# A change to a kernel

A Trainium2 kernel in raw Bass. Each change is traced through the code before it is run; then its result is given, and at the end why.

## The inputs

From the reference program:

~~~python
kernel_name = 'mk_seq_postln_d1_jaxref_r8_fe4c9a'
~~~

The reference program's inputs, by name, type and shape:

~~~text
L0_attn_X: float32 [32, 256, 128]
L0_attn_Wq: float32 [2, 8, 128, 16]
L0_attn_Wk: float32 [2, 8, 128, 16]
L0_attn_Wv: float32 [2, 8, 128, 16]
L0_attn_W_G: float32 [2, 128, 128]
L0_attn_W_O: float32 [2, 128, 128]
L0_attn_gn_w: float32 [2, 128]
L0_attn_gn_b: float32 [2, 128]
L0_attn_ln1_w: float32 [2, 128]
L0_attn_ln1_b: float32 [2, 128]
L0_attn_ln2_w: float32 [2, 128]
L0_attn_ln2_b: float32 [2, 128]
L0_attn_ffn_w1: float32 [2, 128, 512]
L0_attn_ffn_b1: float32 [2, 512]
L0_attn_ffn_w2: float32 [2, 512, 128]
L0_attn_ffn_b2: float32 [2, 128]
L0_ffn_ln_g: float32 [128]
L0_ffn_ln_b: float32 [128]
L0_ffn_wq: float32 [128, 128]
L0_ffn_wk: float32 [128, 128]
L0_ffn_wv: float32 [128, 128]
L0_ffn_wo: float32 [128, 128]
L0_ffn_gate_w: float32 [8, 128]
L0_ffn_w1: float32 [8, 128, 512]
L0_ffn_b1: float32 [8, 512]
L0_ffn_w2: float32 [8, 512, 128]
L0_ffn_b2: float32 [8, 128]
~~~

## The kernel

This version passes the check below. Parts that the changes do not touch are left out, as marked.

~~~python
from contextlib import ExitStack
import concourse.bass as bass
from concourse import mybir
F32 = mybir.dt.float32
BF16 = mybir.dt.bfloat16
ALU = mybir.AluOpType
ACT = mybir.ActivationFunctionType
AX = mybir.AxisListType
P = 128
D = 128
FFN = 512
NF = FFN // P
LAYERS = 2
SEQS, L = 32, 256
UNIT = 512
NC = UNIT // P
SPU = UNIT // L
UNITS = SEQS // SPU
TURNS = UNITS // 2
EPS = 1e-5
PARTS = 3
Q_PART = (0, 0, 1, 1, 0, 2)
K_PART = (0, 1, 0, 1, 2, 0)
TERMS = len(Q_PART)
RH, RE = 8, 16
RROWS = TERMS * RE
HEADS = SPU * RH
STACK_DMAS = 2 * TERMS
AH, AE = 32, 4
QUADS = 4
TILES = AH // QUADS
SLOT = 8
EXPERTS = 8
VW = 2 * AE
def flat(t):
    return t.rearrange("p a b -> p (a b)")
def layer_norm_stats(nc, dve, src, bn, mv, halves_done, halves_seen, done, count):
    for c in range(NC):
        last = nc.vector.bn_stats(bn[:, c], src[:, c])
    last.then_inc(halves_done, 1)
    dve.wait_ge(halves_done, count)
    dve.sem_inc(halves_seen, 1)
    for c in range(NC):
        last = nc.vector.bn_aggr(mv[:, c], bn[:, c])
    last.then_inc(done, 1)
# ... lines 46 to 50 left out
def normalise(nc, dve, src, dst, mv, rstd, rstd_done, count, done):
    dve.wait_ge(rstd_done, count)
    for c in range(NC):
        last = nc.vector.tensor_scalar(dst[:, c], src[:, c], mv[:, c, 0:1], rstd[:, c:c + 1],
                                       ALU.subtract, ALU.mult)
    last.then_inc(done, 1)
def retention_block(nc, bank, x1_all, X, Wq, Wk, Wv, W_G, W_O, gn_w, gn_b, ln1_w, ln1_b, ln2_w, ln2_b,
                    ffn_w1, ffn_b1, ffn_w2, ffn_b2, c_xpos, c_mask, c_ident):
    x_units = X.rearrange("(n s) (h p) d -> p n (s h) d", s=SPU, p=P)
    with ExitStack() as ctx:
        def sb(name, shape, dt=F32):
            return ctx.enter_context(nc.sbuf_tensor(name, shape, dt))
        def two(name, shape, dt=F32):
            return [sb(f"{name}{u}", shape, dt) for u in range(2)]
        used = []
        def sem(name):
            used.append(nc.alloc_semaphore(name))
            return used[-1]
        def sems(names):
            return [[sem(f"{n}_{u}") for u in range(2)] for n in names.split()]
# ... lines 71 to 99 left out
        part = two("part", [P, 2, PARTS, UNIT], BF16)
# ... lines 101 to 107 left out
        PB = 4
        prob = [[sb(f"prob{u}{i}", [P, 3, P]) for i in range(PB)] for u in range(2)]
# ... lines 110 to 124 left out
        part_done = [sems(f"{q}_part0 {q}_part1 {q}_part2") for q in "qk"]
        part_left = sems("q_left k_left")
        stacked, = sems("stacked")
        v_ready, tanh_done, gate_done, gates_done = sems("v_ready tanh_done gate_done gates_done")
# ... lines 129 to 136 left out
        def B(u, i):
            return bank[4 * u + i]
        def norm_count(it, l, second=0):
            return it * (2 * LAYERS + 1) + (2 * l + second + 1)
        def chunk(t, c):
            return t[:, c * P:(c + 1) * P]
        F_BANK = (2, 3, 0, 1)
        S_BANK = (3, 0)
# ... lines 145 to 204 left out
            def times_v(u, n, j):
                s, h = j // RH, j % RH
                pair, odd = h // 2, h % 2
                pe.wait_ge(s_masked[u], (n - 1) * HEADS + (j + 1))
                o = B(u, 1)[32 * pair:32 * pair + 32, s * L:(s + 1) * L]
                p = prob[u][j % PB]
                nc.tensor.matmul(o, v_pad[u][:, 2 * s, h], flat(p[:, 0:2]),
                                 start=(odd == 0), stop=False, skip_group_check=True)
                nc.tensor.matmul(o[:, P:L], v_pad[u][:, 2 * s + 1, h], p[:, 2],
                                 start=False, stop=(odd == 1), skip_group_check=True
                                 ).then_inc(pv_mm[u], 1)
# ... lines 216 to 473 left out
                for u in range(2):
                    normalise(nc, dve, resb[u], xh[u], mv[u], rstd[u], n_root[u], norm_count(it, LAYERS), x1_ready[u])
    return used
def attention_block(nc, bank, x1_all, out, ln_g, ln_b, wq, wk, wv, wo, w1, b1, w2, b2, c_ident):
    out_units = out.rearrange("(n s) (h p) d -> p n (s h) d", s=SPU, p=P)
    SLOTS = 2 * SPU * TILES
    FIRST, LEAD = 6, 10
    FILLS = 4
    PAIR_TILES = SPU * TILES
    QROWS = AE * TERMS * QUADS
    LN_AT, TURN_AT, Q_AT, K_AT, V_AT, PARTS_AT = (3, 18), (5, 20), (6, 21), (7, 22), (11, 27), (10, 26)
    O_AT, OT_AT, F1_AT, F2_AT = (13, 29), (14, 30), (15, 31), (16, 31)
    MAX_AT = {0: 1, 8: 2, 16: 3, 24: 4}
    ATT_AT = {3: 0, 11: 1, 19: 2, 27: 3}
    with ExitStack() as ctx:
        def sb(name, shape, dt=F32):
            return ctx.enter_context(nc.sbuf_tensor(name, shape, dt))
        def two(name, shape, dt=F32):
            return [sb(f"{name}{u}", shape, dt) for u in range(2)]
        sem = nc.alloc_semaphore
# ... lines 494 to 507 left out
        hT = sb("a_hT", [P, UNIT])
        left = sb("left", [P, UNIT])
        part = sb("a_part", [P, 2, PARTS, UNIT], BF16)
        q_bd = two("q_bd", [P, TILES, QUADS, UNIT], BF16)
        k_dense = two("k_dense", [P, TILES, UNIT], BF16)
        v_ones = two("v_ones", [P, NC, AH, VW])
        mx = two("mx", [P, 2, TILES, QUADS])
        m_neg, m_left = sb("m_neg", [P, 2, QUADS, TILES]), sb("m_left", [P, 2, QUADS, TILES])
        m_part = sb("m_part", [P, 2, P], BF16)
        mT = sb("mT", [P, L], BF16)
        prob = two("a_prob", [P, 2, QUADS, L])
        pv_s = sb("pv_s", [P, TILES, L])
        att_n, att_d = sb("att_n", [P, UNIT]), sb("att_d", [P, UNIT])
        att_r, att = sb("att_r", [P, UNIT]), sb("att", [P, UNIT])
        x_res, x_b2 = sb("x_res", [P, NC, D]), sb("x_b2", [P, NC, D])
        o_s, oT = sb("o_s", [P, NC, D]), sb("oT", [P, UNIT])
        hidden = sb("a_hidden", [P, NF, UNIT])
        y_s, y_out = sb("y_s", [P, NC, D]), sb("y_out", [P, NC, D])
        bn2, mv2, var2, rstd2 = (sb("a_bn2", [P, NC, 6]), sb("a_mv2", [P, NC, 2]), sb("a_var2", [P, NC]),
                                 sb("a_rstd2", [P, NC]))
        loaded, ready_dve, ready_pool = sem("a_loaded"), sem("a_ready_dve"), sem("a_ready_pool")
        x_ln_in, n_half, n_seen, n_stat, n_var, n_root, xh_done = map(sem, (
            "x_ln_in", "an_half", "an_seen", "an_stat", "an_var", "an_root", "xh_done"))
        x_turn, hT_done = sem("x_turn"), sem("hT_done")
        qk_mm = [sem("aq_mm"), sem("ak_mm")]
        part_done = [[sem(f"a{q}_part{i}") for i in range(PARTS)] for q in "qk"]
        part_left = [sem("aq_left"), sem("ak_left")]
        parts_free, stacked = sem("parts_free"), sem("a_stacked")
        v_mm, v_ready = sem("av_mm"), sem("av_ready")
        a_mm, a_max, b_mm, b_exp, pv_mm, pv_out, pv_moved = map(sem, (
            "a_mm", "a_max", "b_mm", "b_exp", "apv_mm", "pv_out", "pv_moved"))
        m_neg_done, m_part0, m_left_done, m_part1, m_part2, m_turn, mT_done, m_in = map(sem, (
            "m_neg_done", "m_part0", "m_left_done", "m_part1", "m_part2", "m_turn", "mT_done", "m_in"))
        sums_inv, att_done, o_mm, x_res_in, o_done, o_turn, oT_done = map(sem, (
            "sums_inv", "att_done", "ao_mm", "x_res_in", "o_done", "o_turn", "oT_done"))
        w_in, f1_mm, gelu, f2_mm, x_b2_done, y_sum = map(sem, (
            "w_in", "af1_mm", "a_gelu", "af2_mm", "x_b2_done", "y_sum"))
        n2_half, n2_seen, n2_stat, n2_var, n2_root, y_ready, stored, sp_seen = map(sem, (
            "n2_half", "n2_seen", "n2_stat", "n2_var", "n2_root", "y_ready", "stored", "sp_seen"))
        W_DMAS = 4
        def wait(eng, s, n):
            if not isinstance(n, int) or n > 0:
                eng.wait_ge(s, n)
        def chunk(t, c):
            return t[:, c * P:(c + 1) * P]
        def where(T):
            return (T // PAIR_TILES) % 2, (T // TILES) % SPU, T % TILES
        A_BANK = bank[0:2]
        B_BANK = bank[2:5]
        PV_BANK, PREP, TAIL = bank[5], bank[6], bank[7]
        loads = [(ident[:], c_ident), (wqk_raw[:, 0], wq), (wqk_raw[:, 1], wk), (wv_s[:], wv),
# ... lines 559 to 567 left out
        def _(sp):
# ... lines 569 to 571 left out
            def load_x_ln(p):
                p, n = sp.snap(p), sp.snap(p * 1)
                wait(sp, xh_done, n)
                sp.dma_start(x_ln[:].unsqueeze(1), x1_all[:, bass.ds(p, 1)]).then_inc(x_ln_in, 16)
            def load_x_res(p):
                p, n = sp.snap(p), sp.snap(p * 1)
                wait(sp, o_done, n)
                sp.sem_inc(sp_seen, 1)
                wait(sp, x_b2_done, n)
                sp.dma_start(x_res[:].unsqueeze(1), x1_all[:, bass.ds(p, 1)]).then_inc(x_res_in, 16)
            def load_expert(p, e, u):
                e = sp.snap(e)
                if u == 1 or not isinstance(p, int):
                    wait(sp, f2_mm, p - 1)
                    sp.sem_inc(sp_seen, 1)
                    wait(sp, x_b2_done, p - 1)
                    sp.sem_inc(sp_seen, 1)
                with nc.allow_non_contiguous_dma("bias by feature"):
                    sp.dma_start(w1_s[u][:].unsqueeze(1), w1.rearrange("e p n -> p e n")[:, bass.ds(e, 1)]
                                 ).then_inc(w_in, 16)
                    sp.dma_start(w2_s[u][:].unsqueeze(1), w2.rearrange("e (f p) n -> p e f n", p=P)[:, bass.ds(e, 1)]
                                 ).then_inc(w_in, 16)
                    sp.dma_start(b1_s[u][:].unsqueeze(1), b1.rearrange("e (f p) -> p e f", p=P)[:, bass.ds(e, 1)]
                                 ).then_inc(w_in, 16)
                    sp.dma_start(b2_s[u][:], b2[bass.ds(e, 1)].to_broadcast([P, D])).then_inc(w_in, 16)
            def spread_parts(p, u):
                n = p + 1
                wait(sp, b_mm, (p - 1) * (PAIR_TILES * FILLS))
                sp.sem_inc(parts_free, 1)
                for i, parts in ((1, K_PART), (0, Q_PART)):
                    for c in sorted(range(TERMS), key=lambda c: parts[c]):
                        wait(sp, part_done[i][parts[c]], n)
                        if i == 1:
                            sp.dma_start(k_dense[u][c:QROWS:TERMS], part[:, 1, parts[c]]).then_inc(stacked, 16)
                        else:
                            for j in range(QUADS):
                                r = QROWS // QUADS
                                sp.dma_start(q_bd[u][r * j + c:r * (j + 1):TERMS, :, j],
                                             part[32 * j:32 * (j + 1), 0, parts[c]]).then_inc(stacked, 16)
            def spread_max(h, u, s):
                wait(sp, mT_done, h + 1)
                sp.sem_inc(sp_seen, 1)
                for j in range(QUADS):
                    sp.dma_start(q_bd[u][QROWS + PARTS * j:QROWS + PARTS * (j + 1), :, j, s * L:(s + 1) * L],
                                 mT[j * PARTS * TILES:(j + 1) * PARTS * TILES]).then_inc(m_in, 16)
            def collect(h, s):
                wait(sp, att_done, h if s == 0 else h - 1)
                sp.sem_inc(sp_seen, 1)
                wait(sp, pv_out, (h + 1) * (TILES // 2))
                for j in range(QUADS):
                    for k, dst in enumerate((att_n, att_d)):
                        sp.dma_start(dst[32 * j:32 * (j + 1), s * L:(s + 1) * L],
                                     pv_s[32 * j + AE * k:32 * j + AE * (k + 1)]).then_inc(pv_moved, 16)
            def store(p):
                p, n = sp.snap(p), sp.snap(p + 1)
                wait(sp, y_ready, n)
                sp.dma_start(out_units[:, bass.ds(p, 1)], y_out[:].unsqueeze(1)).then_inc(stored, 16)
            def slots(it, last):
                for k in range(SLOTS):
                    if k in MAX_AT and not (last and MAX_AT[k] > 3):
                        g = MAX_AT[k]
                        spread_max(it * 4 + g, (g // 2) % 2, g % 2)
                    if k in ATT_AT:
                        collect(it * 4 + ATT_AT[k], ATT_AT[k] % 2)
                    if k == 1 and not last:
                        load_x_ln(it * 2 + 2)
                    if k == 16 and not last:
                        load_x_ln(it * 2 + 3)
                    if k == 4:
                        load_x_res(it * 2)
                    if k == 20:
                        load_x_res(it * 2 + 1)
                    if k == 4:
                        load_expert(it * 2 + 1, (it * 2 + 1) % EXPERTS, 1)
                    if k == 24 and not last:
                        load_expert(it * 2 + 2, (it * 2 + 2) % EXPERTS, 0)
                    for u in range(2):
                        if k == PARTS_AT[u] and not last:
                            spread_parts(it * 2 + 2 + u, u)
                    if k == F2_AT[0] + 3:
                        store(it * 2)
                    if k == SLOTS - 1:
                        store(it * 2 + 1)
            load_x_ln(0)
            load_expert(0, 0, 0)
            spread_parts(0, 0)
            load_x_ln(1)
            spread_parts(1, 1)
            spread_max(0, 0, 0)
            with sp.Fori(0, TURNS - 1) as it:
                slots(it, False)
            slots(TURNS - 1, True)
            sp.wait_ge(stored, 16 * UNITS)
        @block.tensor
        def _(pe):
# ... lines 667 to 669 left out
            def prep_turn(p):
                wait(pe, xh_done, p + 1)
                wait(pe, v_ready, p)
                wait(pe, mT_done, 1 if isinstance(p, int) and p == 2 else 0)
                for c in range(NC):
                    t = nc.tensor.transpose(chunk(PREP, c), xh[:, c], ident[:])
                t.then_inc(x_turn, 1)
            def prep_qk(p, i):
                wait(pe, hT_done, p + 1)
                if i == 1:
                    wait(pe, part_left[0], p + 1)
                nc.tensor.matmul(PREP[:], wqk_p[:, i].rearrange("p j d t -> p (j d t)"), hT[:], start=True, stop=True
                                 ).then_inc(qk_mm[i], 1)
            def prep_v(p):
                wait(pe, part_left[1], p + 1)
                for c in range(NC):
                    t = nc.tensor.matmul(chunk(PREP, c), chunk(hT, c), wv_s[:], start=True, stop=True)
                t.then_inc(v_mm, 1)
            def turn_max(h):
                wait(pe, m_part2, h + 1)
                for q in range(2):
                    t = nc.tensor.matmul(chunk(PREP, q), m_part[:, q], ident_bf[:], start=True, stop=True)
                t.then_inc(m_turn, 1)
            def a_fill(it, a, f):
                u, s, t = where(a)
                n = (it * SLOTS + a) * FILLS + f
                if f == 0 and t == 0 and s == 0:
                    wait(pe, stacked, (it * 2 + (a // PAIR_TILES + 1)) * (16 * TERMS * (1 + QUADS)))
                wait(pe, a_max, n - 1)
                for i in range(2):
                    j = 2 * (f % 2) + i
                    q0 = s * L + (f // 2) * P
                    m = nc.tensor.matmul(A_BANK[f % 2][:, i * L:(i + 1) * L], q_bd[u][0:QROWS, t, j, q0:q0 + P],
                                         k_dense[u][0:QROWS, t, s * L:(s + 1) * L], start=True, stop=True)
                m.then_inc(a_mm, 1)
            def b_fill(it, T, f):
                u, s, t = where(T)
                n = T * FILLS + f
                if f == 0 and t == 0:
                    wait(pe, m_in, (it * 4 + (T // TILES + 1)) * (16 * QUADS))
                prev = n - 2 if n >= FIRST * FILLS + 3 else min(n, FIRST * FILLS)
                if n < 24:
                    prev = n - 2
                wait(pe, b_exp, it * (SLOTS * FILLS) + prev)
                j, k0 = 2 * (f % 2), s * L + (f // 2) * P
                nc.tensor.matmul(B_BANK[n % 3][:], k_dense[u][:, t, k0:k0 + P],
                                 q_bd[u][:, t, j:j + 2, s * L:(s + 1) * L], start=True, stop=True).then_inc(b_mm, 1)
            def times_v(it, T):
                u, s, t = where(T)
                n = it * SLOTS + T
# ... lines 720 to 736 left out
            def turn_o(p):
                wait(pe, o_done, p + 1)
                for c in range(NC):
                    t = nc.tensor.transpose(chunk(TAIL, c), o_s[:, c], ident[:])
                t.then_inc(o_turn, 1)
            def expert_in(p, u, f, bank_read, n_read):
                if f == 0:
                    wait(pe, w_in, (p + 1) * (16 * W_DMAS))
                    wait(pe, bank_read, n_read)
                wait(pe, oT_done, p + 1)
                if f >= 2:
                    wait(pe, gelu, p * NF + (f - 1))
                nc.tensor.matmul((PREP, TAIL)[f % 2][:], w1_s[u][:, f * P:(f + 1) * P], oT[:], start=True, stop=True
                                 ).then_inc(f1_mm, 1)
# ... lines 751 to 757 left out
            def slots(it, last):
                for k in range(SLOTS):
                    T, a = FIRST + k, FIRST + LEAD + k
                    for f in range(FILLS):
                        for u in range(2):
                            p = it * 2 + 2 + u
                            if f == 0 and not last:
                                if k == TURN_AT[u]:
                                    wait(pe, mT_done, it * 4 + (2, 4)[u])
                                    if u == 1:
                                        wait(pe, gelu, it * (2 * NF) + 3)
                                    prep_turn(p)
                                if k == Q_AT[u]:
                                    prep_qk(p, 0)
                                if k == K_AT[u]:
                                    prep_qk(p, 1)
                                if k == V_AT[u]:
                                    wait(pe, mT_done, it * 4 + (3, 5)[u])
                                    prep_v(p)
                            p = it * 2 + u
                            if f == 0 and k == O_AT[u]:
                                project(p)
                            if f == 0 and k == OT_AT[u]:
                                turn_o(p)
                            if k == F1_AT[u]:
                                if last:
                                    expert_in(p, u, f, mT_done, it * 4 + (3, 4)[u])
                                else:
                                    expert_in(p, u, f, v_ready, it * 2 + 3 + u)
                        if f == 0 and k in MAX_AT and not (last and MAX_AT[k] > 3):
                            if k == 0:
                                wait(pe, gelu, it * (2 * NF))
                                wait(pe, mT_done, it * 4 + 1)
                            if k == 8 and not last:
                                wait(pe, part_left[1], it * 2 + 3)
                            if k == 16:
                                wait(pe, gelu, it * (2 * NF) + 3)
                            if k == 24:
                                wait(pe, part_left[1], it * 2 + 4)
                            turn_max(it * 4 + MAX_AT[k])
                        if not (last and T >= SLOTS):
                            b_fill(it, T, f)
                        if not (last and a >= SLOTS):
                            a_fill(it, a, f)
                        if f == 1 and not (last and T > SLOTS):
                            times_v(it, T - 1)
                    for u in range(2):
                        if k == F2_AT[u]:
                            expert_out(it * 2 + u, u)
# ... lines 807 to 809 left out
                prep_qk(p, 1)
                prep_v(p)
            for T in range(-LEAD, FIRST):
                if T + LEAD == TILES:
                    wait(pe, v_ready, 2)
                    turn_max(0)
                for f in range(FILLS):
                    if T >= 0:
                        b_fill(0, T, f)
# ... lines 819 to 825 left out
        def _(act):
# ... lines 827 to 832 left out
                                     ).then_inc(hT_done, 1)
            def first_part(p, i):
                if i == 0:
                    wait(act, stacked, p * (16 * TERMS * (1 + QUADS)))
                wait(act, qk_mm[i], p + 1)
                nc.scalar.activation(part[:, i, 0], PREP[:], ACT.Copy).then_inc(part_done[i][0], 1)
            def second_part(p, i):
                wait(act, part_left[i], p + 1)
                nc.scalar.activation(part[:, i, 1], left[:], ACT.Copy).then_inc(part_done[i][1], 1)
            def keep_v(p, u):
                wait(act, v_mm, p + 1)
                wait(act, pv_mm, (p - 1) * PAIR_TILES)
                nc.scalar.activation(v_ones[u][:, :, :, 0:AE], PREP[:].rearrange("p (c h d) -> p c h d", c=NC, d=AE),
                                     ACT.Copy).then_inc(v_ready, 1)
            def keep_max(h):
                wait(act, m_in, h * (16 * QUADS))
                wait(act, m_turn, h + 1)
                nc.scalar.activation(mT[:], PREP[:, 0:L], ACT.Copy).then_inc(mT_done, 1)
            def exp(it, T, f):
                n = T * FILLS + f
                wait(act, b_mm, it * (SLOTS * FILLS) + (n + 1))
                if f == 0:
                    wait(act, pv_mm, it * SLOTS + (T - 1))
                j = 2 * (f % 2)
                nc.scalar.activation(prob[T % 2][:, f // 2, j:j + 2].rearrange("p j q -> p (j q)"), B_BANK[n % 3][:],
                                     ACT.Exp, scale=AE ** -0.5).then_inc(b_exp, 1)
            def keep_pv(it, T):
                t = T % TILES
                if t == 1:
                    wait(act, pv_moved, (it * 4 + T // TILES) * (16 * 2 * QUADS))
                wait(act, pv_mm, it * SLOTS + (T + 1))
                nc.scalar.activation(pv_s[:, t - 1:t + 1].rearrange("p t q -> p (t q)"), PV_BANK[:], ACT.Copy
                                     ).then_inc(pv_out, 1)
            def keep_oT(p):
                wait(act, o_turn, p + 1)
                wait(act, f1_mm, p * NF)
                nc.scalar.activation(oT[:], TAIL[:], ACT.Copy).then_inc(oT_done, 1)
# ... lines 870 to 875 left out
            def slots(it, last):
                for k in range(SLOTS):
                    T = FIRST + k
                    for u in range(2):
                        p = it * 2 + 2 + u
                        if not last:
                            if k == TURN_AT[u]:
                                scale_hT(p)
                            for i, at in enumerate((Q_AT, K_AT)):
                                if k == at[u]:
                                    first_part(p, i)
                            if k == V_AT[u]:
                                keep_v(p, u)
                        if k == OT_AT[u]:
                            keep_oT(it * 2 + u)
                        if k == F1_AT[u]:
                            gelus(it * 2 + u, u)
                    if k in MAX_AT and not (last and MAX_AT[k] > 3):
                        keep_max(it * 4 + MAX_AT[k])
                    for f in range(FILLS):
                        if not (last and T >= SLOTS):
                            exp(it, T, f)
                        if f == 1:
                            for u in range(2):
                                for i, at in enumerate((Q_AT, K_AT)):
                                    if k == at[u] and not last:
                                        second_part(it * 2 + 2 + u, i)
                        if f == 2 and T % 2 == 0 and not (last and T > SLOTS):
                            keep_pv(it, T - 1)
# ... lines 905 to 908 left out
                    second_part(p, i)
                keep_v(p, p)
            for T in range(-LEAD, FIRST):
                if T + LEAD == TILES:
                    keep_max(0)
                for f in range(FILLS):
                    if T >= 0:
                        exp(0, T, f)
# ... lines 917 to 922 left out
        def _(pool):
# ... lines 924 to 932 left out
            def norm_root(p):
                inverse_root(nc, pool, mv, var, rstd, eps, minus_half, n_stat, n_var, n_root, p + 1)
            def third_part(p, i):
                wait(pool, part_done[i][1], p + 1)
                nc.gpsimd.tensor_tensor(part[:, i, 2], left[:], part[:, i, 1], ALU.subtract
                                        ).then_inc(part_done[i][2], 1)
            def split_max(h, par):
                def parts(c):
                    return m_part[:, :, 0:PARTS * QUADS * TILES].rearrange(
                        "p q (j c t) -> p q j c t", j=QUADS, c=PARTS)[:, :, :, c]
                src = mx[par][:].rearrange("p q t j -> p q j t")
                wait(pool, a_max, (h + 1) * (TILES * FILLS))
                nc.gpsimd.tensor_tensor(m_neg[:], src, minus_one[:], ALU.mult).then_inc(m_neg_done, 1)
                wait(pool, m_turn, h)
                nc.gpsimd.tensor_tensor(parts(0), src, minus_one[:], ALU.mult).then_inc(m_part0, 1)
                wait(pool, m_neg_done, h + 1)
                wait(pool, m_part0, h + 1)
                nc.gpsimd.tensor_tensor(m_left[:], m_neg[:], parts(0), ALU.subtract).then_inc(m_left_done, 1)
                wait(pool, m_left_done, h + 1)
                nc.gpsimd.tensor_tensor(parts(1), m_left[:], zero[:], ALU.add).then_inc(m_part1, 1)
                wait(pool, m_part1, h + 1)
                nc.gpsimd.tensor_tensor(parts(2), m_left[:], parts(1), ALU.subtract).then_inc(m_part2, 1)
# ... lines 955 to 962 left out
            def slots(it, last):
                for k in range(SLOTS):
                    if k in MAX_AT and not (last and MAX_AT[k] > 3):
                        split_max(it * 4 + MAX_AT[k], MAX_AT[k] % 2)
                    for u in range(2):
                        if not last:
                            p = it * 2 + 2 + u
                            if k == LN_AT[u]:
                                norm_root(p)
                            for i, at in enumerate((Q_AT, K_AT)):
                                if k == at[u]:
                                    third_part(p, i)
                        if k == O_AT[u] - 1:
                            add_b2(it * 2 + u, u)
                        if k == F2_AT[u]:
                            out_root(it * 2 + u)
            for p in range(2):
                norm_root(p)
                for i in range(2):
                    third_part(p, i)
            split_max(0, 0)
            with pool.Fori(0, TURNS - 1) as it:
                slots(it, False)
            slots(TURNS - 1, True)
        @block.vector
        def _(dve):
# ... lines 989 to 999 left out
            def norm_stats(p):
                wait(dve, x_ln_in, (p + 1) * 16)
                layer_norm_stats(nc, dve, x_ln, bn, mv, n_half, n_seen, n_stat, p + 1)
            def norm_apply(p):
                wait(dve, x_turn, p)
                normalise(nc, dve, x_ln, xh, mv, rstd, n_root, p + 1, xh_done)
            def take_first_part(p, i):
                if i == 0:
                    wait(dve, part_done[1][2], p)
                else:
                    wait(dve, part_done[0][2], p + 1)
                wait(dve, part_done[i][0], p + 1)
                nc.vector.tensor_tensor(left[:], PREP[:], part[:, i, 0], ALU.subtract).then_inc(part_left[i], 1)
            def maxima(it, a, f):
                u, s, t = where(a)
                n = (it * SLOTS + a) * FILLS + f
                if t == 0 and f == 0:
                    wait(dve, m_left_done, it * 4 + (a // TILES - 1))
                wait(dve, a_mm, n + 1)
                q, j = f // 2, 2 * (f % 2)
                nc.vector.tensor_reduce(mx[s][:, q, t, j:j + 2], A_BANK[f % 2][:].rearrange("p (j k) -> p j k", j=2),
                                        AX.X, ALU.max).then_inc(a_max, 1)
            def attend_half(it, g):
                s, h, p = g % 2, it * 4 + g, it * 2 + g // 2
                c = slice(s * L, (s + 1) * L)
                wait(dve, pv_moved, (h + 1) * (16 * 2 * QUADS))
                nc.vector.reciprocal(att_r[:, c], att_d[:, c]).then_inc(sums_inv, 1)
                wait(dve, sums_inv, h + 1)
                wait(dve, o_mm, p)
                nc.vector.tensor_tensor(att[:, c], att_n[:, c], att_r[:, c], ALU.mult).then_inc(att_done, 1)
            def add_residual(p):
                wait(dve, o_mm, p + 1)
                wait(dve, x_res_in, (p + 1) * 16)
                wait(dve, o_turn, p)
                nc.vector.tensor_tensor(flat(o_s), TAIL[:], flat(x_res), ALU.add).then_inc(o_done, 1)
            def add_expert(p):
                wait(dve, f2_mm, p + 1)
                wait(dve, x_b2_done, p + 1)
                wait(dve, y_ready, p)
                nc.vector.tensor_tensor(flat(y_s), TAIL[:], flat(x_b2), ALU.add).then_inc(y_sum, 1)
                wait(dve, y_sum, p + 1)
                layer_norm_stats(nc, dve, y_s, bn2, mv2, n2_half, n2_seen, n2_stat, p + 1)
            def finish(p):
                wait(dve, stored, p * 16)
                normalise(nc, dve, y_s, y_out, mv2, rstd2, n2_root, p + 1, y_ready)
            def slots(it, last):
                for k in range(SLOTS):
                    a = FIRST + LEAD + k
                    for f in range(FILLS):
                        if not (last and a >= SLOTS):
                            maxima(it, a, f)
                        for u in range(2):
                            p = it * 2 + 2 + u
                            if not last:
                                if (k, f) == (LN_AT[u], 0):
                                    norm_stats(p)
                                if (k, f) == (LN_AT[u] + 1, 0):
                                    norm_apply(p)
                                for i, at in enumerate((Q_AT, K_AT)):
                                    if (k, f) == (at[u], 1):
                                        take_first_part(p, i)
                            p = it * 2 + u
                            if (k, f) == (O_AT[u], 1):
                                add_residual(p)
                            if (k, f) == (F2_AT[u], 3):
                                add_expert(p)
                            if k == F2_AT[u] + (1 - u) and f == 3:
                                finish(p)
                        if f == 3 and k in ATT_AT:
                            g = ATT_AT[k]
                            attend_half(it, g)
# ... lines 1071 to 1081 left out
def build(nc, out, attn_in, ffn_in, c_xpos, c_mask, c_ident):
    with ExitStack() as ctx:
        bank = [ctx.enter_context(nc.psum_tensor(f"bank{i}", [P, 512], F32)) for i in range(8)]
        x1_all = ctx.enter_context(nc.sbuf_tensor("x1_all", [P, UNITS, NC, D], F32))
        used = retention_block(nc, bank, x1_all, *attn_in, c_xpos, c_mask, c_ident)
        nc.clear_and_free_semaphores(used)
        nc.all_engine_barrier()
        attention_block(nc, bank, x1_all, out, *ffn_in, c_ident)
def constants():
    import numpy as np
    pos = np.arange(L, dtype=np.float32)
# ... lines 1093 to 1108 left out
_A = ["X", "Wq", "Wk", "Wv", "W_G", "W_O", "gn_w", "gn_b", "ln1_w", "ln1_b", "ln2_w", "ln2_b",
      "ffn_w1", "ffn_b1", "ffn_w2", "ffn_b2"]
_F = ["ln_g", "ln_b", "wq", "wk", "wv", "wo", "w1", "b1", "w2", "b2"]
def kernel(**inputs):
# ... lines 1113 to 1120 left out
    for k, v in arrays.items():
        args[k] = nc.dram_tensor(k, v.shape, mybir.dt.from_np(v.dtype), kind="ExternalInput").ap()
    out = nc.dram_tensor("out_0_dram", (SEQS, L, D), F32, kind="ExternalOutput").ap()
# ... lines 1124 to 1128 left out
~~~

## The check

Each version is built for the chip and then run in the instruction-level simulator with its race detector on. The run must end, and the outputs must be finite and agree with the reference within bounds. A version can fail by a data race, a semaphore race, a deadlock, NaN or inf, wrong values, a read of memory that it has not written, or a refusal by the build. The simulator fills memory that was never written with NaN and refuses most reads of bytes that still belong to an earlier tile.

## Change 1, to the kernel above

~~~diff
--- before.py
+++ after.py
@@ -19,8 +19,8 @@
 TURNS = UNITS // 2
 EPS = 1e-5
 PARTS = 3
-Q_PART = (0, 0, 1, 1, 0, 2)
-K_PART = (0, 1, 0, 1, 2, 0)
+Q_PART = (0, 0, 0, 1, 1, 2)
+K_PART = (0, 1, 2, 0, 1, 0)
 TERMS = len(Q_PART)
 RH, RE = 8, 16
 RROWS = TERMS * RE
@@ -474,17 +474,18 @@
                 for u in range(2):
                     normalise(nc, dve, resb[u], xh[u], mv[u], rstd[u], n_root[u], norm_count(it, LAYERS), x1_ready[u])
     return used
-def attention_block(nc, bank, x1_all, out, ln_g, ln_b, wq, wk, wv, wo, w1, b1, w2, b2, c_ident):
+def attention_block(nc, bank, x1_all, terms, out, ln_g, ln_b, wq, wk, wv, wo, w1, b1, w2, b2, c_ident):
     out_units = out.rearrange("(n s) (h p) d -> p n (s h) d", s=SPU, p=P)
     SLOTS = 2 * SPU * TILES
-    FIRST, LEAD = 6, 10
+    FIRST, LEAD = 10, 10
     FILLS = 4
     PAIR_TILES = SPU * TILES
     QROWS = AE * TERMS * QUADS
-    LN_AT, TURN_AT, Q_AT, K_AT, V_AT, PARTS_AT = (3, 18), (5, 20), (6, 21), (7, 22), (11, 27), (10, 26)
-    O_AT, OT_AT, F1_AT, F2_AT = (13, 29), (14, 30), (15, 31), (16, 31)
-    MAX_AT = {0: 1, 8: 2, 16: 3, 24: 4}
-    ATT_AT = {3: 0, 11: 1, 19: 2, 27: 3}
+    LN_AT, TURN_AT, Q_AT, K_AT, V_AT, PARTS_AT = (2, 17), (3, 19), (5, 21), (6, 22), (8, 24), (7, 23)
+    O_AT, OT_AT, F1_AT, F2_AT = (10, 26), (11, 27), (13, 29), (14, 30)
+    MAX_AT = {4: 2, 12: 3, 20: 4, 28: 5}
+    ATT_AT = {0: 0, 7: 1, 15: 2, 23: 3}
+    SPREAD_WRITES, SPREAD_READS = 6, 2 * QUADS
     with ExitStack() as ctx:
         def sb(name, shape, dt=F32):
             return ctx.enter_context(nc.sbuf_tensor(name, shape, dt))
@@ -508,7 +509,7 @@
         hT = sb("a_hT", [P, UNIT])
         left = sb("left", [P, UNIT])
         part = sb("a_part", [P, 2, PARTS, UNIT], BF16)
-        q_bd = two("q_bd", [P, TILES, QUADS, UNIT], BF16)
+        q_bd = two("q_bd", [P, QUADS, TILES, UNIT], BF16)
         k_dense = two("k_dense", [P, TILES, UNIT], BF16)
         v_ones = two("v_ones", [P, NC, AH, VW])
         mx = two("mx", [P, 2, TILES, QUADS])
@@ -516,13 +517,13 @@
         m_part = sb("m_part", [P, 2, P], BF16)
         mT = sb("mT", [P, L], BF16)
         prob = two("a_prob", [P, 2, QUADS, L])
-        pv_s = sb("pv_s", [P, TILES, L])
+        pv_s = two("pv_s", [P, TILES, L])
         att_n, att_d = sb("att_n", [P, UNIT]), sb("att_d", [P, UNIT])
-        att_r, att = sb("att_r", [P, UNIT]), sb("att", [P, UNIT])
+        att = sb("att", [P, UNIT])
         x_res, x_b2 = sb("x_res", [P, NC, D]), sb("x_b2", [P, NC, D])
         o_s, oT = sb("o_s", [P, NC, D]), sb("oT", [P, UNIT])
         hidden = sb("a_hidden", [P, NF, UNIT])
-        y_s, y_out = sb("y_s", [P, NC, D]), sb("y_out", [P, NC, D])
+        y_s = sb("y_s", [P, NC, D])
         bn2, mv2, var2, rstd2 = (sb("a_bn2", [P, NC, 6]), sb("a_mv2", [P, NC, 2]), sb("a_var2", [P, NC]),
                                  sb("a_rstd2", [P, NC]))
         loaded, ready_dve, ready_pool = sem("a_loaded"), sem("a_ready_dve"), sem("a_ready_pool")
@@ -532,7 +533,7 @@
         qk_mm = [sem("aq_mm"), sem("ak_mm")]
         part_done = [[sem(f"a{q}_part{i}") for i in range(PARTS)] for q in "qk"]
         part_left = [sem("aq_left"), sem("ak_left")]
-        parts_free, stacked = sem("parts_free"), sem("a_stacked")
+        terms_out, stacked = sem("terms_out"), sem("a_stacked")
         v_mm, v_ready = sem("av_mm"), sem("av_ready")
         a_mm, a_max, b_mm, b_exp, pv_mm, pv_out, pv_moved = map(sem, (
             "a_mm", "a_max", "b_mm", "b_exp", "apv_mm", "pv_out", "pv_moved"))
@@ -552,6 +553,8 @@
             return t[:, c * P:(c + 1) * P]
         def where(T):
             return (T // PAIR_TILES) % 2, (T // TILES) % SPU, T % TILES
+        def b_bank(n):
+            return (n - FIRST * FILLS) % 3
         A_BANK = bank[0:2]
         B_BANK = bank[2:5]
         PV_BANK, PREP, TAIL = bank[5], bank[6], bank[7]
@@ -595,24 +598,32 @@
                                  ).then_inc(w_in, 16)
                     sp.dma_start(b2_s[u][:], b2[bass.ds(e, 1)].to_broadcast([P, D])).then_inc(w_in, 16)
             def spread_parts(p, u):
-                n = p + 1
+                wait(sp, stacked, p * (16 * SPREAD_READS))
+                sp.sem_inc(sp_seen, 1)
+                for part_of, i in ((Q_PART, 0), (K_PART, 1)):
+                    for c0, c1 in ((0, 3), (3, 5), (5, 6)):
+                        for q in range(part_of[c0], part_of[c1 - 1] + 1):
+                            wait(sp, part_done[i][q], p + 1)
+                            if q < part_of[c1 - 1]:
+                                sp.sem_inc(sp_seen, 1)
+                        dst = terms[i, c0:c1].rearrange("c r n -> r c n")
+                        if i == 0:
+                            src = part[:, 0, part_of[c0]].unsqueeze(1).to_broadcast([P, c1 - c0, UNIT])
+                        else:
+                            src = part[:, 1, 0:c1 - c0]
+                        sp.dma_start(dst, src).then_inc(terms_out, 16)
                 wait(sp, b_mm, (p - 1) * (PAIR_TILES * FILLS))
-                sp.sem_inc(parts_free, 1)
-                for i, parts in ((1, K_PART), (0, Q_PART)):
-                    for c in sorted(range(TERMS), key=lambda c: parts[c]):
-                        wait(sp, part_done[i][parts[c]], n)
-                        if i == 1:
-                            sp.dma_start(k_dense[u][c:QROWS:TERMS], part[:, 1, parts[c]]).then_inc(stacked, 16)
-                        else:
-                            for j in range(QUADS):
-                                r = QROWS // QUADS
-                                sp.dma_start(q_bd[u][r * j + c:r * (j + 1):TERMS, :, j],
-                                             part[32 * j:32 * (j + 1), 0, parts[c]]).then_inc(stacked, 16)
+                sp.sem_inc(sp_seen, 1)
+                wait(sp, terms_out, (p + 1) * (16 * SPREAD_WRITES))
+                r = QROWS // QUADS
+                for j in range(QUADS):
+                    for i, dst in ((1, k_dense[u][r * j:r * (j + 1)]), (0, q_bd[u][r * j:r * (j + 1), j])):
+                        sp.dma_start(dst, terms[i, :, 32 * j:32 * (j + 1)]).then_inc(stacked, 16)
             def spread_max(h, u, s):
                 wait(sp, mT_done, h + 1)
                 sp.sem_inc(sp_seen, 1)
                 for j in range(QUADS):
-                    sp.dma_start(q_bd[u][QROWS + PARTS * j:QROWS + PARTS * (j + 1), :, j, s * L:(s + 1) * L],
+                    sp.dma_start(q_bd[u][QROWS + PARTS * j:QROWS + PARTS * (j + 1), j, :, s * L:(s + 1) * L],
                                  mT[j * PARTS * TILES:(j + 1) * PARTS * TILES]).then_inc(m_in, 16)
             def collect(h, s):
                 wait(sp, att_done, h if s == 0 else h - 1)
@@ -621,11 +632,11 @@
                 for j in range(QUADS):
                     for k, dst in enumerate((att_n, att_d)):
                         sp.dma_start(dst[32 * j:32 * (j + 1), s * L:(s + 1) * L],
-                                     pv_s[32 * j + AE * k:32 * j + AE * (k + 1)]).then_inc(pv_moved, 16)
+                                     pv_s[s][32 * j + AE * k:32 * j + AE * (k + 1)]).then_inc(pv_moved, 16)
             def store(p):
                 p, n = sp.snap(p), sp.snap(p + 1)
                 wait(sp, y_ready, n)
-                sp.dma_start(out_units[:, bass.ds(p, 1)], y_out[:].unsqueeze(1)).then_inc(stored, 16)
+                sp.dma_start(out_units[:, bass.ds(p, 1)], y_s[:].unsqueeze(1)).then_inc(stored, 16)
             def slots(it, last):
                 for k in range(SLOTS):
                     if k in MAX_AT and not (last and MAX_AT[k] > 3):
@@ -633,17 +644,17 @@
                         spread_max(it * 4 + g, (g // 2) % 2, g % 2)
                     if k in ATT_AT:
                         collect(it * 4 + ATT_AT[k], ATT_AT[k] % 2)
-                    if k == 1 and not last:
+                    if k == 0 and not last:
                         load_x_ln(it * 2 + 2)
-                    if k == 16 and not last:
+                    if k == 15 and not last:
                         load_x_ln(it * 2 + 3)
-                    if k == 4:
+                    if k == 1:
+                        load_expert(it * 2 + 1, (it * 2 + 1) % EXPERTS, 1)
+                    if k == 6:
                         load_x_res(it * 2)
-                    if k == 20:
+                    if k == 21:
                         load_x_res(it * 2 + 1)
-                    if k == 4:
-                        load_expert(it * 2 + 1, (it * 2 + 1) % EXPERTS, 1)
-                    if k == 24 and not last:
+                    if k == 17 and not last:
                         load_expert(it * 2 + 2, (it * 2 + 2) % EXPERTS, 0)
                     for u in range(2):
                         if k == PARTS_AT[u] and not last:
@@ -657,7 +668,8 @@
             spread_parts(0, 0)
             load_x_ln(1)
             spread_parts(1, 1)
-            spread_max(0, 0, 0)
+            for h in range(2):
+                spread_max(h, 0, h)
             with sp.Fori(0, TURNS - 1) as it:
                 slots(it, False)
             slots(TURNS - 1, True)
@@ -670,7 +682,6 @@
             def prep_turn(p):
                 wait(pe, xh_done, p + 1)
                 wait(pe, v_ready, p)
-                wait(pe, mT_done, 1 if isinstance(p, int) and p == 2 else 0)
                 for c in range(NC):
                     t = nc.tensor.transpose(chunk(PREP, c), xh[:, c], ident[:])
                 t.then_inc(x_turn, 1)
@@ -687,6 +698,7 @@
                 t.then_inc(v_mm, 1)
             def turn_max(h):
                 wait(pe, m_part2, h + 1)
+                wait(pe, mT_done, h)
                 for q in range(2):
                     t = nc.tensor.matmul(chunk(PREP, q), m_part[:, q], ident_bf[:], start=True, stop=True)
                 t.then_inc(m_turn, 1)
@@ -694,12 +706,12 @@
                 u, s, t = where(a)
                 n = (it * SLOTS + a) * FILLS + f
                 if f == 0 and t == 0 and s == 0:
-                    wait(pe, stacked, (it * 2 + (a // PAIR_TILES + 1)) * (16 * TERMS * (1 + QUADS)))
+                    wait(pe, stacked, (it * 2 + (a // PAIR_TILES + 1)) * (16 * SPREAD_READS))
                 wait(pe, a_max, n - 1)
                 for i in range(2):
                     j = 2 * (f % 2) + i
                     q0 = s * L + (f // 2) * P
-                    m = nc.tensor.matmul(A_BANK[f % 2][:, i * L:(i + 1) * L], q_bd[u][0:QROWS, t, j, q0:q0 + P],
+                    m = nc.tensor.matmul(A_BANK[f % 2][:, i * L:(i + 1) * L], q_bd[u][0:QROWS, j, t, q0:q0 + P],
                                          k_dense[u][0:QROWS, t, s * L:(s + 1) * L], start=True, stop=True)
                 m.then_inc(a_mm, 1)
             def b_fill(it, T, f):
@@ -707,13 +719,12 @@
                 n = T * FILLS + f
                 if f == 0 and t == 0:
                     wait(pe, m_in, (it * 4 + (T // TILES + 1)) * (16 * QUADS))
-                prev = n - 2 if n >= FIRST * FILLS + 3 else min(n, FIRST * FILLS)
-                if n < 24:
-                    prev = n - 2
+                first = FIRST * FILLS
+                prev = first if first <= n < first + 3 else n - 2
                 wait(pe, b_exp, it * (SLOTS * FILLS) + prev)
                 j, k0 = 2 * (f % 2), s * L + (f // 2) * P
-                nc.tensor.matmul(B_BANK[n % 3][:], k_dense[u][:, t, k0:k0 + P],
-                                 q_bd[u][:, t, j:j + 2, s * L:(s + 1) * L], start=True, stop=True).then_inc(b_mm, 1)
+                nc.tensor.matmul(B_BANK[b_bank(n)][:], k_dense[u][:, t, k0:k0 + P],
+                                 q_bd[u][:, j:j + 2, t, s * L:(s + 1) * L], start=True, stop=True).then_inc(b_mm, 1)
             def times_v(it, T):
                 u, s, t = where(T)
                 n = it * SLOTS + T
@@ -739,10 +750,10 @@
                 for c in range(NC):
                     t = nc.tensor.transpose(chunk(TAIL, c), o_s[:, c], ident[:])
                 t.then_inc(o_turn, 1)
-            def expert_in(p, u, f, bank_read, n_read):
+            def expert_in(p, u, f, halves):
                 if f == 0:
                     wait(pe, w_in, (p + 1) * (16 * W_DMAS))
-                    wait(pe, bank_read, n_read)
+                    wait(pe, mT_done, halves)
                 wait(pe, oT_done, p + 1)
                 if f >= 2:
                     wait(pe, gelu, p * NF + (f - 1))
@@ -764,15 +775,13 @@
                             if f == 0 and not last:
                                 if k == TURN_AT[u]:
                                     wait(pe, mT_done, it * 4 + (2, 4)[u])
-                                    if u == 1:
-                                        wait(pe, gelu, it * (2 * NF) + 3)
                                     prep_turn(p)
                                 if k == Q_AT[u]:
+                                    wait(pe, mT_done, it * 4 + (3, 5)[u])
                                     prep_qk(p, 0)
                                 if k == K_AT[u]:
                                     prep_qk(p, 1)
                                 if k == V_AT[u]:
-                                    wait(pe, mT_done, it * 4 + (3, 5)[u])
                                     prep_v(p)
                             p = it * 2 + u
                             if f == 0 and k == O_AT[u]:
@@ -780,20 +789,12 @@
                             if f == 0 and k == OT_AT[u]:
                                 turn_o(p)
                             if k == F1_AT[u]:
-                                if last:
-                                    expert_in(p, u, f, mT_done, it * 4 + (3, 4)[u])
-                                else:
-                                    expert_in(p, u, f, v_ready, it * 2 + 3 + u)
+                                expert_in(p, u, f, it * 4 + (4, 4 if last else 6)[u])
                         if f == 0 and k in MAX_AT and not (last and MAX_AT[k] > 3):
-                            if k == 0:
-                                wait(pe, gelu, it * (2 * NF))
-                                wait(pe, mT_done, it * 4 + 1)
-                            if k == 8 and not last:
-                                wait(pe, part_left[1], it * 2 + 3)
-                            if k == 16:
-                                wait(pe, gelu, it * (2 * NF) + 3)
-                            if k == 24:
-                                wait(pe, part_left[1], it * 2 + 4)
+                            if k in (4, 20) and not last:
+                                wait(pe, hT_done, it * 2 + (3 if k == 4 else 4))
+                            if k in (12, 28) and not last:
+                                wait(pe, v_ready, it * 2 + (3 if k == 12 else 4))
                             turn_max(it * 4 + MAX_AT[k])
                         if not (last and T >= SLOTS):
                             b_fill(it, T, f)
@@ -810,9 +811,9 @@
                 prep_qk(p, 1)
                 prep_v(p)
             for T in range(-LEAD, FIRST):
-                if T + LEAD == TILES:
+                if T in (-2, 6):
                     wait(pe, v_ready, 2)
-                    turn_max(0)
+                    turn_max((T + 2) // TILES)
                 for f in range(FILLS):
                     if T >= 0:
                         b_fill(0, T, f)
@@ -833,7 +834,7 @@
                                      ).then_inc(hT_done, 1)
             def first_part(p, i):
                 if i == 0:
-                    wait(act, stacked, p * (16 * TERMS * (1 + QUADS)))
+                    wait(act, terms_out, p * (16 * SPREAD_WRITES))
                 wait(act, qk_mm[i], p + 1)
                 nc.scalar.activation(part[:, i, 0], PREP[:], ACT.Copy).then_inc(part_done[i][0], 1)
             def second_part(p, i):
@@ -854,14 +855,14 @@
                 if f == 0:
                     wait(act, pv_mm, it * SLOTS + (T - 1))
                 j = 2 * (f % 2)
-                nc.scalar.activation(prob[T % 2][:, f // 2, j:j + 2].rearrange("p j q -> p (j q)"), B_BANK[n % 3][:],
+                nc.scalar.activation(prob[T % 2][:, f // 2, j:j + 2].rearrange("p j q -> p (j q)"), B_BANK[b_bank(n)][:],
                                      ACT.Exp, scale=AE ** -0.5).then_inc(b_exp, 1)
             def keep_pv(it, T):
                 t = T % TILES
                 if t == 1:
-                    wait(act, pv_moved, (it * 4 + T // TILES) * (16 * 2 * QUADS))
+                    wait(act, pv_moved, (it * 4 + (T // TILES - 1)) * (16 * 2 * QUADS))
                 wait(act, pv_mm, it * SLOTS + (T + 1))
-                nc.scalar.activation(pv_s[:, t - 1:t + 1].rearrange("p t q -> p (t q)"), PV_BANK[:], ACT.Copy
+                nc.scalar.activation(pv_s[T // TILES % 2][:, t - 1:t + 1].rearrange("p t q -> p (t q)"), PV_BANK[:], ACT.Copy
                                      ).then_inc(pv_out, 1)
             def keep_oT(p):
                 wait(act, o_turn, p + 1)
@@ -909,8 +910,8 @@
                     second_part(p, i)
                 keep_v(p, p)
             for T in range(-LEAD, FIRST):
-                if T + LEAD == TILES:
-                    keep_max(0)
+                if T in (-2, 6):
+                    keep_max((T + 2) // TILES)
                 for f in range(FILLS):
                     if T >= 0:
                         exp(0, T, f)
@@ -980,7 +981,8 @@
                 norm_root(p)
                 for i in range(2):
                     third_part(p, i)
-            split_max(0, 0)
+            for h in range(2):
+                split_max(h, h)
             with pool.Fori(0, TURNS - 1) as it:
                 slots(it, False)
             slots(TURNS - 1, True)
@@ -1023,10 +1025,10 @@
                 s, h, p = g % 2, it * 4 + g, it * 2 + g // 2
                 c = slice(s * L, (s + 1) * L)
                 wait(dve, pv_moved, (h + 1) * (16 * 2 * QUADS))
-                nc.vector.reciprocal(att_r[:, c], att_d[:, c]).then_inc(sums_inv, 1)
+                nc.vector.reciprocal(att_d[:, c], att_d[:, c]).then_inc(sums_inv, 1)
                 wait(dve, sums_inv, h + 1)
                 wait(dve, o_mm, p)
-                nc.vector.tensor_tensor(att[:, c], att_n[:, c], att_r[:, c], ALU.mult).then_inc(att_done, 1)
+                nc.vector.tensor_tensor(att[:, c], att_n[:, c], att_d[:, c], ALU.mult).then_inc(att_done, 1)
             def add_residual(p):
                 wait(dve, o_mm, p + 1)
                 wait(dve, x_res_in, (p + 1) * 16)
@@ -1035,16 +1037,18 @@
             def add_expert(p):
                 wait(dve, f2_mm, p + 1)
                 wait(dve, x_b2_done, p + 1)
-                wait(dve, y_ready, p)
+                wait(dve, stored, p * 16)
                 nc.vector.tensor_tensor(flat(y_s), TAIL[:], flat(x_b2), ALU.add).then_inc(y_sum, 1)
                 wait(dve, y_sum, p + 1)
                 layer_norm_stats(nc, dve, y_s, bn2, mv2, n2_half, n2_seen, n2_stat, p + 1)
             def finish(p):
-                wait(dve, stored, p * 16)
-                normalise(nc, dve, y_s, y_out, mv2, rstd2, n2_root, p + 1, y_ready)
+                normalise(nc, dve, y_s, y_s, mv2, rstd2, n2_root, p + 1, y_ready)
             def slots(it, last):
                 for k in range(SLOTS):
                     a = FIRST + LEAD + k
+                    for u in range(2):
+                        if k == LN_AT[u] + 1 and not last:
+                            norm_apply(it * 2 + 2 + u)
                     for f in range(FILLS):
                         if not (last and a >= SLOTS):
                             maxima(it, a, f)
@@ -1053,8 +1057,6 @@
                             if not last:
                                 if (k, f) == (LN_AT[u], 0):
                                     norm_stats(p)
-                                if (k, f) == (LN_AT[u] + 1, 0):
-                                    norm_apply(p)
                                 for i, at in enumerate((Q_AT, K_AT)):
                                     if (k, f) == (at[u], 1):
                                         take_first_part(p, i)
@@ -1086,7 +1088,8 @@
         used = retention_block(nc, bank, x1_all, *attn_in, c_xpos, c_mask, c_ident)
         nc.clear_and_free_semaphores(used)
         nc.all_engine_barrier()
-        attention_block(nc, bank, x1_all, out, *ffn_in, c_ident)
+        terms = nc.dram_tensor("terms", [2, TERMS, P, UNIT], BF16, kind="Internal").ap()
+        attention_block(nc, bank, x1_all, terms, out, *ffn_in, c_ident)
 def constants():
     import numpy as np
     pos = np.arange(L, dtype=np.float32)
~~~

### Trace

1. Hunks, in order.
- `Q_PART`/`K_PART`: the same six pairs, reordered.
- New argument `terms`; `FIRST` 10; all slot tables; `SPREAD_WRITES` 6, `SPREAD_READS` 8.
- `q_bd` becomes [P, j, t, n].
- `pv_s` doubled; `att_r` and `y_out` removed.
- `terms_out` replaces `parts_free`; new `b_bank`.
- `spread_parts` goes through DRAM; `spread_max`, `collect`, `store` reindexed.
- SP slots moved; two prologue `spread_max`.
- PE: PREP waits, `stacked` count, `b_fill` `prev`, `expert_in`, prologue `turn_max`.
- ACT: `first_part`, `exp` bank, `keep_pv` wait, prologue `keep_max`.
- Pool: two prologue `split_max`.
- DVE: in-place reciprocal and normalise, `stored` wait moved, `norm_apply` moved.
- `build`: DRAM tensor `terms`.

2. Left out: `project`, `times_v`, `expert_out`, `gelus`, `add_b2`, the fill of `q_bd`, parts of the prologues, the retention uses of `Q_PART`, and several buffers. SBUF grows by 8−2−2 = 4 KiB; the total cannot be formed.

3. Layout. Do q and k rows match? The writes put q parts 0,0,0,1,1,2 and k parts 0:3, 0:2, 0:1 into `terms`, as the new tuples say. Read j moves 6×32 rows into 24 partitions × 8 tiles: partition 24j+4c+d, tile t, on both sides. Only the SBUF source repeats (broadcast); `terms[i, c0:c1]` names each element once, and all six terms are written before the read.

4. `terms_out`, `stacked`. SP waits `terms_out` 96(p+1), the full six writes. It waits `stacked` 128p before rewriting `terms`, so spreads never overlap. `first_part(p,0)` waits 96p before overwriting `part`. `wait(sp, b_mm, (p-1)*64)`: p=2 needs tile 15 (k=5), spread at k=7; p=3 needs tile 31 (k=21), spread at k=23. PE asks for 384 at a=32 (k=12) and 512 at a=48 (k=28). All are reachable.

5. PREP, in PE order. k=3 turn waits `mT_done` 4it+2. k=4 `turn_max` waits `hT_done`. k=5 waits `mT_done` 4it+3, k=6 `part_left[0]`, k=8 `part_left[1]`, k=12 `v_ready`, k=13 `mT_done` 4it+4. Slots 19 to 29 repeat this with 4it+4, 4it+5, 4it+6. The last turn has `wait(pe, mT_done, h)` at k=4 and 12. The dropped `gelu` waits leave the gelu read of PREP (k=13, 29) to `expert_out` (k=14, 30), which is unseen.

6. B banks. The prologue runs n=0..39 with `prev = n-2`, so exp n−3, same bank, is done. A turn runs n=40..167; `b_bank(167)` = 127%3 = 1 and the next turn restarts at 0. For n=40..42 `prev` = 40 plus 128·it, which is every earlier exp. ACT uses the same `b_bank`.

7. Deadlock? `split_max(2)` needs `a_max` 96, a=23 at k=3; `turn_max` is at k=4, `b_fill` T=16 at k=6. PE at k=3 waits `xh_done`; `norm_apply` now precedes the maxima of k=3, so DVE needs nothing from PE's k=3. Prologue: h=0 at T=−2 needs a=7 (T=−3), h=1 at T=6 needs a=15 (T=5). Collects at k=0,7,15,23 need `keep_pv` at T=8,16,24,32, that is previous k=30 (or prologue), 6, 14, 22. `keep_v` at k=8, 24 needs `times_v` from k=6, 22. No cycle appears in the printed lines.

8. `y_s`. `add_expert(p)` waits `stored` 16p; store p−1 was issued at k=17 or k=31 and waited `y_ready`, so the dropped `y_ready` wait is implied. In-place DVE operands overlap exactly, and `sums_inv` separates reciprocal from multiply.

9. `w_in`. Loads at k=17 and k=1 share it. The Trainium skill, "DMA: Bandwidth & Descriptors", states that an engine's semaphore write lands after all its earlier writes. The 128-partition `load_x_res` (k=6, k=21) lies between the loads and uses all 16 engines; `x_res_in` → `o_done` → `turn_o` → `f2_mm` leads to the next load's `wait(sp, f2_mm, p - 1)`. The earlier load has landed by then.

10. `pv_moved`. Each collect adds 8×16 = 128. Before, half H could not start `keep_pv` until 128H, so collect H followed the completion of collect H−1. Now ACT waits 128(H−1) only. This still protects `pv_s[H%2]`. What keeps collect H apart from collect H−1? Even H waits `att_done` H, which follows DVE's wait for 128H. Odd H waits `att_done` H−1 only, which excludes `attend_half(H-1)`.

11. Odd H, early and middle turns. H=1: `attend_half` at (0,3) waits 128; `maxima` (1,0) follows; `a_fill` (1,2) waits that `a_max`; `times_v(15)` at k=6 → `pv_mm` → `pv_out` 8 → collect 1. H=3 has the same chain from k=15 to k=22. In the last turn H=29 still has maxima after k=0, as they run to k=11.

12. Last turn, it=7, H=31. `not (last and a >= SLOTS)` stops maxima at k=12. `attend_half(7,2)` at (15,3) waits `pv_moved` 31×128 = 3968. Collect 31 at k=23 waits `att_done` 30 (halves up to 29) and `pv_out` 128. ACT's wait at T−1=25 is 30×128 = 3840, which excludes collect 30. Other SP waits after k=15: `store(14)` waits `y_ready` 15 from `finish`, which DVE runs before `attend_half` at (15,3); `load_x_res(15)` waits `o_done` 15 (k=10) and `x_b2_done` 15 (k=9). Nobody waits on those two DMAs before k=23. On PE, `b_fill` waits only ACT, and `m_in` 2048 at T=24 comes from DMAs issued at k=12, before collect 30.

13. So in the printed lines nothing puts the completion of collect 30 before the issue of collect 31. The same skill page warns that two DMAs in flight on one semaphore let the later one's increments fill the earlier count, and that completion is not FIFO per issuing engine. With a 4-partition source k=4, so the sequencer posts 12 per DMA at issue: collect 31 can add 96 without data. The wait for 3968 can be met while rows of `att_n`/`att_d` columns 0:256 are unwritten.

14. Weighing. Steps 3 to 9 close, apart from unseen space and `expert_out`. The one fault shown is the `pv_moved` wait of step 12, present in the program's ordering on every schedule, although eight slots of slack make wrong numbers unlikely. The stale read of `att_d` is its consequence and ranks second; a space refusal is possible but unsupported. The forecast is a semaphore race in the last turn.

Verdict before the run: it fails with a semaphore race (chance of passing: 30 in 100).

### Result

The version failed with a semaphore race.

~~~text
SemaphoreRace: SP (I-2528) increments semaphore 132:pv_moved from 3968 to 3984 and is not ordered after DVE (I-7959)'s wait for it >= 3968, which can be met by SP (I-2511) (incremented it to 3856), SP (I-2512) (incremented it to 3872), SP (I-2513) (incremented it to 3888), SP (I-2514) (incremented it to 3904), SP (I-2515) (incremented it to 3920), SP (I-2516) (incremented it to 3936), SP (I-2517) (incremented it to 3952), SP (I-2518) (incremented it to 3968) and also by SP (I-2512) (incremented it to 3872), SP (I-2513) (incremented it to 3888), SP (I-2514) (incremented it to 3904), SP (I-2515) (incremented it to 3920), SP (I-2516) (incremented it to 3936), SP (I-2517) (incremented it to 3952), SP (I-2518) (incremented it to 3968) and this update: on hardware the wait may pass after either.
~~~

## Trying a fix

Steps 12 and 13 found this fault. I-2511 to I-2518 are collect 30's eight DMAs, I-2528 is the first of collect 31, and I-7959 is `attend_half`'s wait for 31×128 = 3968. Collect 31 must wait `att_done` 31, which comes after I-7959.

~~~diff
--- before.py
+++ after.py
@@ -627,5 +627,5 @@
                                  mT[j * PARTS * TILES:(j + 1) * PARTS * TILES]).then_inc(m_in, 16)
             def collect(h, s):
-                wait(sp, att_done, h if s == 0 else h - 1)
+                wait(sp, att_done, h)
                 sp.sem_inc(sp_seen, 1)
                 wait(sp, pv_out, (h + 1) * (TILES // 2))
~~~

Each collect h now follows `attend_half(h-1)`, whose wait counts h×128, so no later increment can fill it. Odd collects sit at k=7 and k=23, behind halves at (0,3) and (15,3); those halves need only earlier collects, so no cycle appears. No semaphore count or buffer changes. The remaining risk is a fault the race hid: the unseen `expert_out`, or values from the new layouts, which are compared only at the end. Chance of passing: 87 in 100.

The patched version passed the check.

The patched version, not run on a chip, passed: the race is gone and no second fault showed. `wait(sp, att_done, h)` cures it and gives up only issuing an odd collect before the preceding half. "Collect 31 must wait `att_done` 31" is too strong: a wait on SP for all of collect 30's increments would also do. The forecast's worry about the unseen `expert_out` did not materialise under the check. "Those halves need only earlier collects" is too narrow: `attend_half` also has `wait(dve, o_mm, p)`, which for the half before collect 31 is `o_mm` 15, from `project(14)` at k=10. The body of `project` is left out, so the absence of a cycle rests there on the passing run.

## Why change 1 failed

A later increment is safe when it is ordered after the wait, or after the increments that the wait counted. Before the change `keep_pv` supplied the second order: its wait for `(it * 4 + T // TILES) * (16 * 2 * QUADS)` made `pv_out` imply that the previous collect had landed.

The Trainium skill, "DMA: Bandwidth & Descriptors", reports stale reads on trn2 when two in-flight DMAs share a semaphore, so a chip is exposed too; eight slots of slack likely make it rare (not run).

The trace in hindsight. Steps 10 and 12 decided it, and both hold: step 10 named the lost protection and step 12 the turn in which nothing replaces it.

Step 9 holds for the k=1 load too. For p=2it+1 the load's wait is `f2_mm` 2it, met at k=30 of the previous turn through that turn's `load_x_res(it * 2 + 1)`, which follows the k=17 load. The step leaves out the first turn, where `f2_mm` 0 waits for nothing; there `load_x_ln(1)` follows `load_expert(0, 0, 0)`, and `spread_parts(1, 1)` waits for parts computed from it.

Step 13's k=4 was inferred from the source shape (not run). Step 5 rested on the left-out `gelus` and `expert_out`, step 2 on unseen buffers; the patched version keeps those lines, and the build accepted the space.

To carry over. When a buffer is doubled and its refill wait is relaxed by one batch, check whether that wait also kept successive DMA batches on one semaphore apart. Recheck this in the last turn, where `last` drops instructions that ordered the engines indirectly.
